# A change to a kernel

A Trainium2 kernel in raw Bass. Each change is traced through the code before it is run; then its result is given, and at the end why.

## The inputs

From the reference program:

~~~python
kernel_name = 'mk_dlrm_tower_d1_rec_r8_42eb0e'
~~~

The reference program's inputs, by name, type and shape:

~~~text
dense_ctx: float32 [512, 16]
ids: int32 [512, 39]
tbl_0: float32 [125000, 16]
tbl_1: float32 [12500, 16]
tbl_2: float32 [1250, 16]
tbl_3: float32 [1000, 16]
tbl_4: float32 [1250, 16]
tbl_5: float32 [1000, 16]
tbl_6: float32 [125000, 16]
tbl_7: float32 [1250, 16]
tbl_8: float32 [1250, 16]
tbl_9: float32 [125000, 16]
tbl_10: float32 [125000, 16]
tbl_11: float32 [12500, 16]
tbl_12: float32 [1250, 16]
tbl_13: float32 [125000, 16]
tbl_14: float32 [1000, 16]
tbl_15: float32 [125000, 16]
tbl_16: float32 [1250, 16]
tbl_17: float32 [1000, 16]
tbl_18: float32 [1250, 16]
tbl_19: float32 [1250, 16]
tbl_20: float32 [1000, 16]
tbl_21: float32 [1250, 16]
tbl_22: float32 [1000, 16]
tbl_23: float32 [125000, 16]
tbl_24: float32 [125000, 16]
tbl_25: float32 [1250, 16]
tbl_26: float32 [1250, 16]
tbl_27: float32 [125000, 16]
tbl_28: float32 [1000, 16]
tbl_29: float32 [125000, 16]
tbl_30: float32 [1250, 16]
tbl_31: float32 [1000, 16]
tbl_32: float32 [1250, 16]
tbl_33: float32 [1000, 16]
tbl_34: float32 [1250, 16]
tbl_35: float32 [125000, 16]
tbl_36: float32 [125000, 16]
tbl_37: float32 [1250, 16]
tbl_38: float32 [1250, 16]
W_top1: float32 [272, 512]
b_top1: float32 [512]
W_top2: float32 [512, 256]
b_top2: float32 [256]
W_top3: float32 [256, 1]
L0_rec_W0: float32 [1, 1521, 128]
L0_rec_W1: float32 [1, 4992, 128]
~~~

## The kernel

This version passes the check below. Parts that the changes do not touch are left out, as marked.

~~~python
from contextlib import ExitStack
import concourse.bass as bass
from concourse import mybir
F32 = mybir.dt.float32
BF16 = mybir.dt.bfloat16
F16 = mybir.dt.float16
F32R = mybir.dt.float32r
I32 = mybir.dt.int32
U8 = mybir.dt.uint8
ACT = mybir.ActivationFunctionType
ALU = mybir.AluOpType
B, M, D = 512, 39, 16
H = 128
CH = 128
NCH = B // CH
BB = 32
NB = CH // BB
GB = 8
NG = BB // GB
COLS = BB * D
P3 = 3 * M
PAIRS = M * (M + 1) // 2
NT = -(-PAIRS // 128)
FULL = NT - 1
LEFT = PAIRS - 128 * FULL
ROWS = [128] * FULL + [96]
DVE_ROUNDS = (1, 3, 5)
ACT_TO = [n - sum(m < n for m in DVE_ROUNDS) for n in range(NT + 1)]
DVE_TO = [n - ACT_TO[n] for n in range(NT + 1)]
LAG = 2
LAG1 = 4
CUTS = (0, 32, 39)
# ... lines 33 to 39 stand in the diff
HALF = D * QB
XBUFS = 3
K = NCH * NB
TILES = NT * K
RING = 4
RING2 = 8
HOT = 5
LATER = 4
DENSE, F1, F2 = 16, 512, 256
M1, M2 = F1 // 128, F2 // 128
SP = 125
VOCAB = [125000, 12500, 1250, 1000, 1250, 1000, 125000, 1250, 1250, 125000, 125000, 12500, 1250, 125000, 1000, 125000,
         1250, 1000, 1250, 1250, 1000, 1250, 1000, 125000, 125000, 1250, 1250, 125000, 1000, 125000, 1250, 1000, 1250,
         1000, 1250, 125000, 125000, 1250, 1250]
ORDER = [f for v in (1250, 1000) for f in range(M) if VOCAB[f] == v] + [f for f in range(M) if VOCAB[f] > 1250]
SETS = [(0, 8, 10), (8, 8, 10), (16, 9, 8)]
# ... lines 56 to 63 stand in the diff
ACT_FIELDS = 5
def build_tower(nc, ids, tables, pair_w_a, pair_w_b, touches, select, w1, w_top1, w_dense, w_top2, b_top2, w_top3,
                dense_t, ident_b, ident_f, own_row, ident_h, row_ids, small_tables, y):
    with ExitStack() as ctx:
        def sb(name, shape, dt=F32):
            return ctx.enter_context(nc.sbuf_tensor(name, shape, dt))
        def bank(name):
            return ctx.enter_context(nc.psum_tensor(name, [128, 512], F32))
# ... lines 72 to 77 stand in the diff
        odd = sb("odd", [128, NCH, NS], I32)
# ... lines 79 to 89 stand in the diff
        bt2 = sb("bt2", [128, M2])
        wt3 = sb("wt3", [128, M2])
        dense_sb = sb("dense_sb", [128, B])
        dense_h1 = sb("dense_h1", [128, M1, B - CH])
        idb = sb("idb", [128, 128], BF16)
# ... lines 95 to 101 stand in the diff
        xblk = sb("xblk", [128, XBUFS, NG, QB, MO])
        with ExitStack() as early:
            def sb_early(name, shape, dt=F32):
                return early.enter_context(nc.sbuf_tensor(name, shape, dt))
            wa = sb_early("wa", [128, NT, H])
# ... lines 107 to 128 stand in the diff
        x1_banks = [bank("x1_bank0"), bank("x1_bank1")]
        g_bank = [bank("g_bank0"), bank("g_bank1")]
        misc_bank = bank("misc_bank")
        h1_banks = ([turn_bank] * M1, [pair_bank[0], pair_bank[1], x1_banks[1], misc_bank])
        h2_banks = ([turn_bank] * M2, [turn_bank, g_bank[0]])
        y_bank = (turn_bank, g_bank[1])
        dense_bank = [g_bank[0], g_bank[1], x1_banks[1], turn_bank]
        id_bank = [turn_bank, x1_banks[0], g_bank[1], misc_bank]
        later_id_bank = [g_bank[0], x1_banks[1]]
        look_bank = [(pair_bank[0], pair_bank[1]), (g_bank[0], turn_bank), (x1_banks[0], g_bank[1])]
# ... lines 139 to 146 left out
        tab_in = [sem(f"tab_in{n}") for n in range(len(SETS))]
# ... lines 148 to 152 left out
        looked_ok = sem("looked_ok")
        picked = sem("picked")
# ... lines 155 to 162 left out
        dense_dve = sem("dense_dve")
        dense_act = sem("dense_act")
        h1_sum = sem("h1_sum")
        gathered = [[sem(f"gathered{c}_{p}") for p in range(len(SPLIT_AT) if c else 1)] for c in range(NCH)]
# ... lines 167 to 169 left out
        split_done = sem("split_done")
# ... lines 171 to 185 left out
        xblk_done = sem("xblk_done")
        l1_done = sem("l1_done")
        later_spread = sem("later_spread")
        later_ids_ok = sem("later_ids_ok")
# ... lines 190 to 193 left out
        x1_done = sem("x1_done")
        g_mm = sem("g_mm")
        g_act = sem("g_act")
        g_dve = sem("g_dve")
# ... lines 198 to 206 left out
        def wait(eng, s, value):
            if value > 0:
                eng.wait_ge(s, value)
# ... lines 210 to 216 left out
        def pieces(c):
            return len(PIECES) + c * len(SPLIT_AT)
        def wait_whole(eng, c, f1):
            if c == 0 or PARTS[c]:
                eng.wait_ge(words_done, lookups(c) if c or f1 == M else sum(f + w <= f1 for f, w, _ in SETS))
# ... lines 222 to 225 left out
            elif f1 == M:
                eng.wait_ge(gathered[0][0], gathers(0))
        def piece(c, f1):
            return pieces(c - 1) + CUTS.index(f1) if c else [end for _, end in PIECES].index(f1) + 1
        def piece_of(c, f):
            return [f < end for end in CUTS[1:]].index(True) if c else 0
        def rows_before(n):
            return sum(PAIRS_OF[:n])
        def halved(bank):
            return bank[0:SP, :].bitcast(F16)
        def bank_fields(n):
            w = SETS[n][1]
            m = -(-w // 2)
            return (look_bank[n][0], 0, m), (look_bank[n][1], m, w - m)
        def looked_rows(bank, fields, row):
            return bank[:, 0:fields * 2 * E].rearrange("b (f r e) -> b f r e", r=2, e=E)[:, :, row, :]
        def nth(c, part):
            return sum(PARTS[:c]) + part
        def picks(c, part):
# ... lines 245 to 252 stand in the diff
            return len(SETS) + sum(parts > 0 for parts in PARTS[:c + 1])
        def gathers(c):
            return 16 * (M - first_gathered(c))
        def turn_banks(c):
            return (x1_banks[0], misc_bank, pair_bank[0]) if c else (turn_bank, misc_bank, pair_bank[0])
        def turned_x(c, part):
            d0, d1 = TURNS[part]
            return (x3[:, c % 2, :, d0:d1, :].rearrange("p g d b -> p d g b"),
                    turn_banks(c)[part][0:P3, 0:(d1 - d0) * CH // 2].bitcast(BF16).rearrange(
                        "p (d g b) -> p d g b", g=NB * NG * 2, b=QB))
        def ended(k):
            return (k + 1) % NB == 0 and (k + 1) // NB in SEAMS
        def block_rows(k):
            return x3[:, k // NB % 2, k % NB * NG * 2:(k % NB + 1) * NG * 2, :, :].rearrange("p g d b -> p (g d b)")
        def hi(n):
            return prod_hi[0:ROWS[n % NT], n % RING2, :]
        def lo(n):
            return prod_lo[:, n % RING2, :] if n % NT < FULL else prod_hi[32:64, n % RING2, :]
        def g_cols(k, pair, half):
            b0 = (k % NB) * BB + pair * 2 * GB
            return g_sb[:, k // NB % 2, :, b0:b0 + 2 * GB].rearrange("p i (g h b) -> p i g h b", g=2, b=QB)[:, :, :, half, :]
# ... lines 274 to 279 stand in the diff
        def x1_halves(k):
            return (slice(0, COLS // 2), slice(COLS // 2, COLS)) if k == K - 1 else (slice(0, COLS),)
        block = ctx.enter_context(nc.Block())
        @block.sync
        def _(sp):
            sp.dma_start(ids_sb[:, :], ids).then_inc(ids_in, 16)
            sp.dma_start(eye_h[:, :], ident_h).then_inc(eye_in, 16)
            sp.dma_start(row_id[:, :, :], row_ids).then_inc(row_id_in, 16)
            sp.dma_start(own[:, :], own_row).then_inc(own_in, 16)
            for n, (f0, w, rows) in enumerate(SETS):
                for at in (slice(0, 112), slice(112, SP)):
# ... lines 291 to 298 left out
            sp.dma_start(dense_sb[:, :], dense_t).then_inc(dense_in, 16)
            sp.wait_ge(gathered[0][0], gathers(0))
            sp.dma_start(idf[:, :], ident_f).then_inc(idf_in, 16)
            for k in range(3):
                sp.wait_ge(xblk_done, k + 1)
                if k == 0:
                    sp.wait_ge(touched, 1)
                    sp.wait_ge(looked_up, len(SETS))
# ... lines 307 to 314 left out
            sp.wait_ge(y_kept, NCH)
            sp.dma_start(y, y_sb[:, :]).then_inc(y_out, 16)
            sp.wait_ge(y_out, 16)
        @block.gpsimd
        def _(pool):
            pool.wait_ge(ids_in, 16)
            for c in range(NCH):
                for f in range(first_gathered(c), M):
                    at = (c * M + f) * D
                    pool.indirect_dma_start(
                        out=emb[:, at:at + D], out_offset=None, in_=tables[f],
                        in_offset=bass.IndirectOffsetOnAxis(ap=ids_sb[:, c * M + f:c * M + f + 1], axis=0),
                    ).then_inc(gathered[c][piece_of(c, f)], 16)
        @block.tensor
        def _(pe):
            def turn(c, part):
# ... lines 331 to 336 stand in the diff
                    mm = pe.transpose(out[:, d - d0, :], parts[:, d, :, :].rearrange("b q i -> b (q i)"), idb[:, :])
                mm.then_inc(turned, 1)
            def select_pair(n):
                k, t = divmod(n, NT)
                if n % (NT * NB) == 0:
                    pe.wait_ge(x3_a, 2 * (k // NB + 1))
                    pe.wait_ge(x3_b, k // NB + 1)
                wait(pe, sq_done, n - 1)
                pe.matmul(pair_bank[n % 2][0:ROWS[t], :], sel[:, t, 0:ROWS[t]], block_rows(k),
                          start=True, stop=True).then_inc(pair_sel, 1)
# ... lines 347 to 352 stand in the diff
                mm.then_inc(xt_done, 1)
            def layer1(n):
                k, t = divmod(n, NT)
# ... lines 356 to 366 stand in the diff
                    pe.matmul(x1_banks[k % 2][:, :], pair_w_hi[p, t, :], lo(n), start=False, stop=False)
                    mm = pe.matmul(x1_banks[k % 2][:, :], pair_w_lo[p, t, :], hi(n), start=False, stop=False)
# ... lines 369 to 374 stand in the diff
                    mm = pe.transpose(turned_x1(k)[:, g * H:(g + 1) * H], x1h[:, g * 128:(g + 1) * 128], idf[:, :])
                mm.then_inc(x1_turned, 1)
            def contract_d(k, pair):
                if k == 0 and pair == 0:
# ... lines 379 to 390 stand in the diff
                        rows = slice(half * HALF, (half + 1) * HALF)
# ... lines 392 to 405 stand in the diff
                    c = [s < LATER * sum(PARTS[:n + 1]) for n in range(NCH)].index(True)
                    f = s - LATER * sum(PARTS[:c])
                    mm = pe.transpose(halved(bank)[:, s % 8 * CH:(s % 8 + 1) * CH],
                                      half_h[:, c, f:f + 1].to_broadcast([128, SP]), eye_h[:, :])
                mm.then_inc(later_spread, 1)
            def layer2(c, i0, i1):
                if i0 == 0:
                    pe.wait_ge(g_act, 2 * NB * (c + 1))
                    pe.wait_ge(g_dve, 2 * NB * (c + 1))
                    wait(pe, y_kept, c)
                for i in range(i0, i1):
                    mm = pe.matmul(turn_bank[:, 0:CH], w1_sb[:, i, :], g_sb[:, c % 2, i, :], start=(i == 0), stop=(i == M - 1))
                if i1 == M:
                    mm.then_inc(z2_mm, 1)
            def columns(banks, m):
                return banks[m][:, m * CH:(m + 1) * CH]
            def h1_part(c, m, part, last=False):
                cols = slice(m * 128, (m + 1) * 128)
                w, rows = ((wtd[:, cols], dense_sb[:, c * CH:(c + 1) * CH]), (wt1[:, 0, cols], g_sb[:, c % 2, M, :]),
                           (wt1[:, 1, cols], z2[:, :]))[part]
# ... lines 426 to 429 left out
            def mlp1(c):
                pe.wait_ge(z2_done, c + 1)
                for m in range(M1):
                    for part in (1, 2):
                        mm = h1_part(c, m, part)
                    mm.then_inc(h1_mm, 1)
            def last_mlp1():
                for m in range(M1):
                    h1_part(NCH - 1, m, 1, True)
                pe.wait_ge(z2_done, NCH)
                for m in range(M1):
                    h1_part(NCH - 1, m, 2, True).then_inc(h1_mm, 1)
            def mlp2(c, last=False):
                if not last:
                    pe.wait_ge(h1_done, M1 * (c + 1))
                for m in range(M2):
                    for q in range(M1):
                        if last and m == 0:
                            pe.wait_ge(h1_done, M1 * c + q + 1)
                        mm = pe.matmul(columns(h2_banks[last], m), wt2[:, q, m * 128:(m + 1) * 128], h1[:, q, :],
                                       start=(q == 0), stop=(q == M1 - 1))
                    mm.then_inc(h2_mm, 1)
            def mlp3(c, last=False):
                if not last:
                    pe.wait_ge(h2_done, M2 * (c + 1))
                for q in range(M2):
                    if last:
                        pe.wait_ge(h2_done, M2 * c + q + 1)
                    mm = pe.matmul(y_bank[last][0:1, 0:CH], wt3[:, q:q + 1], h2[:, q, :], start=(q == 0),
                                   stop=(q == M2 - 1))
                mm.then_inc(y_mm, 1)
            def seam(c):
# ... lines 462 to 469 stand in the diff
                pe.wait_ge(xblk_done, k)
                turn(c, 1)
                pe.wait_ge(sq_done, n - 1)
                turn(c, 2)
                contract_d(k - 1, 1)
# ... lines 475 to 482 left out
            def step(n):
                c, j, t = n // (NT * NB), n // NT % NB, n % NT
                m = n - LAG1
                k, u = divmod(m, NT)
                if c in SEAMS and j == 0 and t < LAG1:
# ... lines 488 to 490 left out
                late = 1 <= c < NCH and j == 0
                if late and t == 0:
                    layer1(m)
                    layer1(m + 1)
                    pe.wait_ge(x1_done, n // NT - 1)
                    turn(c, 0)
                    pe.wait_ge(xblk_done, n // NT)
# ... lines 498 to 500 left out
                    layer1(m + 2)
                if n < TILES:
                    select_pair(n)
                if m >= 0 and (not late or t >= LAG1):
# ... lines 505 to 528 stand in the diff
                    layer2(c - 1, 3 * t, 3 * t + 3)
                if j == 3 and c >= 1 and t < 6 and c not in SEAMS:
                    layer2(c - 1, 21 + 3 * t, 24 + 3 * t)
                if j == 0 and c >= 2 and t == 2:
                    mlp1(c - 2)
# ... lines 534 to 539 left out
            for f in range(NS):
                mm = pe.transpose(halved(id_bank[f // 8])[:, f % 8 * CH:(f % 8 + 1) * CH],
                                  half_h[:, 0, f:f + 1].to_broadcast([128, SP]), eye_h[:, :])
                if f % 8 == 7 or f == NS - 1:
                    mm.then_inc(id_spread, 1)
                if f == 7:
                    for q in range(HEAD_SLOTS // 8):
                        spread_later(q, later_id_bank[q])
            for n in range(len(SETS)):
                pe.wait_ge(tab_hi, n + 1)
                pe.wait_ge(tab_low, n + 1)
                if n == 1:
                    pe.wait_ge(later_ids_ok, 1)
# ... lines 553 to 555 left out
                for r in range(PAIRS_OF[n]):
                    pe.wait_ge(onehot_done, rows_before(n) + r + 1)
                    for bank, first, fields in bank_fields(n):
                        for f in range(fields):
                            rows = tab_parts[n][:, first + f, 2 * r:2 * r + 2, :, :]
                            mm = pe.matmul(bank[:, f * 2 * E:(f + 1) * 2 * E], onehot[n][:, r, first + f, :],
                                           rows.rearrange("p r q d -> p (r q d)"), start=(r == 0 and f == 0),
                                           stop=(r == PAIRS_OF[n] - 1 and f == fields - 1))
                mm.then_inc(looked_up, 1)
            pe.wait_ge(later_ids_ok, HEAD_SLOTS // 8)
            pe.wait_ge(pair_w_in, 48)
            for w_pair in (wa, wb):
                for t in range(NT):
                    mm = pe.matmul(x1_banks[1][0:M, 0:H], touch[0:ROWS[t], t, :], w_pair[0:ROWS[t], t, :],
                                   start=(w_pair is wa and t == 0), stop=(w_pair is wb and t == NT - 1))
            mm.then_inc(touched, 1)
            pe.wait_ge(small_in, 32)
            pe.wait_ge(picked, len(SETS))
# ... lines 574 to 603 left out
            for m in range(M1):
                if m == M1 - 1:
                    pe.wait_ge(g_act, 2 * K)
# ... lines 607 to 612 left out
        def _(dve):
            def split_rest(c, f0=0, f1=M):
                fields = slice(f0 * D, f1 * D)
                wait_whole(dve, c, f1)
                wait(dve, split_mid, pieces(c - 1) if c else 0)
                x = emb[:, c * M * D + f0 * D:c * M * D + f1 * D]
                dve.tensor_tensor(rest[:, fields], x, upper(x), ALU.subtract).then_inc(split_left, 1)
            def split_lo(c, f0=0, f1=M):
                fields = slice(f0 * D, f1 * D)
                dve.wait_ge(split_left, piece(c, f1))
                wait(dve, turned, len(TURNS) * c)
                dve.tensor_tensor(parts[:, :, 2, f0:f1], by_d(rest[:, fields]), by_d(upper(rest[:, fields])),
                                  ALU.subtract).then_inc(split_done, 1)
            def halve_ids():
# ... lines 627 to 630 left out
                dve.tensor_copy(half_h[:, :, :], half_i[:, :, :]).then_inc(half_ok, 1)
                dve.tensor_scalar(odd[:, :, :], small, 1, None, ALU.bitwise_and).then_inc(odd_ok, 1)
            def one_hot(n):
                w = SETS[n][1]
                dve.wait_ge(id_spread, n + 1 if w == 8 else n + 2)
                for r in range(PAIRS_OF[n]):
                    for f0 in range(0, w, 8):
                        f1 = min(f0 + 8, w)
                        last = dve.tensor_scalar(onehot[n][:, r, f0:f1, :].rearrange("p w b -> p (w b)"),
                                                 halved(id_bank[n + f0 // 8])[:, 0:(f1 - f0) * CH], row_id[:, n, r:r + 1],
                                                 None, ALU.is_equal)
                    last.then_inc(onehot_done, 1)
            def keep_low_rest():
                dve.wait_ge(tab_in[2], 32)
                dve.tensor_copy(tab_parts[2][:, ACT_FIELDS:, :, 1:3, :].rearrange("p f r q d -> p (f r) q d"),
                                low_bytes(tab[2][:, ACT_FIELDS:, :, :])).then_inc(tab_low_rest, 1)
            def pick(n):
                dve.wait_ge(odd_ok, 1)
                dve.wait_ge(looked_ok, n + 1)
                for bank, first, fields in bank_fields(n):
                    f0 = SETS[n][0] + first
                    last = dve.copy_predicated(looked[:, f0:f0 + fields, :, :].rearrange("b f q d -> b f (q d)"),
                                               odd[:, 0, f0:f0 + fields].unsqueeze(2).to_broadcast([128, fields, E]),
                                               looked_rows(bank, fields, 1))
# ... lines 655 to 664 stand in the diff
                dve.wait_ge(picked, picks(c, PARTS[c] - 1) if c else n + 1)
                low, words_in = (later_low[:, 0:w * D], later_looked[:, 0:w, :, :]) if c else (
                    low_word[:, f0 * D:(f0 + w) * D], looked[:, f0:f0 + w, :, :])
                dve.scalar_tensor_tensor(low.rearrange("b (f d) -> b f d", d=D), words_in[:, :, 2, :], 256.0,
                                         words_in[:, :, 1, :], ALU.mult, ALU.add).then_inc(low_ok, 1)
                dve.wait_ge(low_ok, done)
                at = (c * M + f0) * D
                dve.tensor_tensor(emb[:, at:at + w * D].bitcast(I32).rearrange("b (f d) -> b f d", d=D),
                                  words_in[:, :, 0, :].bitcast(I32), low.rearrange("b (f d) -> b f d", d=D),
                                  ALU.bitwise_or).then_inc(words_done, 1)
            def keep_turned(c):
                for part in (0, 2):
                    dve.wait_ge(turned, len(TURNS) * c + part + 1)
                    dve.tensor_copy(*turned_x(c, part)).then_inc(x3_a, 1)
            def later_one_hot(c, part, r):
                at = HOT * nth(c, part) + r
                s = LATER * nth(c, part)
                dve.wait_ge(later_ids_ok, s // 8 + 1)
                wait(dve, later_row, at + 1 - HOT)
                dve.tensor_scalar(later_hot[:, r, :, :].rearrange("p w b -> p (w b)"),
                                  later_ids[:, s:s + LATER, :].rearrange("p w b -> p (w b)"),
                                  row_id[:, 0, r:r + 1], None, ALU.is_equal).then_inc(later_hot_done, 1)
            def round_hi(n):
                k, t = divmod(n, NT)
                dve.wait_ge(sq_done, n + 1)
                wait(dve, l1_done, n + 1 - RING2)
                dve.tensor_copy(hi(n), prod[0:ROWS[t], n % RING, :]).then_inc(hi_dve, 1)
            def take_lo(n):
# ... lines 693 to 697 left out
                wait(dve, l1_done, n + 1 - RING2)
                rows = slice(0, 128) if t < FULL else slice(32, 64)
# ... lines 700 to 706 left out
            def spread_x(k):
                dve.wait_ge(xt_done, k + 1)
                wait(dve, g_mm, 2 * (k - XBUFS + 1))
                x_turned = misc_bank[:, 0:NG * MO].rearrange("p (g i) -> p g i", g=NG)[:, :, 0:M]
                dve.tensor_tensor(xblk[:, k % XBUFS, :, :, 0:M], x_turned.unsqueeze(2).to_broadcast([128, NG, QB, M]),
                                  own[:, :].unsqueeze(1).unsqueeze(3).to_broadcast([128, NG, QB, M]),
                                  ALU.mult).then_inc(xblk_done, 1)
            def keep_g(k, pair):
                dve.wait_ge(g_mm, 2 * k + pair + 1)
                dve.tensor_copy(g_cols(k, pair, 1), g_bank_cols(k, pair, 1)).then_inc(g_dve, 1)
            def relu1(c, last=False):
                if last:
                    for m in range(M1):
                        dve.wait_ge(h1_mm, M1 * c + m + 1)
                        dve.tensor_scalar(h1[:, m, :], h1_banks[1][m][:, m * CH:(m + 1) * CH], 0.0, None,
                                          ALU.max).then_inc(h1_done, 1)
                    return
                dve.wait_ge(dense_act, 2)
                dve.wait_ge(dense_dve, 2)
                dve.wait_ge(h1_mm, M1 * (c + 1))
                dve.tensor_tensor(h1[:, :, :], turn_bank[:, :].rearrange("p (m b) -> p m b", m=M1),
                                  dense_h1[:, :, c * CH:(c + 1) * CH], ALU.add).then_inc(h1_sum, 1)
                dve.wait_ge(h1_sum, c + 1)
                dve.tensor_scalar(h1[:, :, :], h1[:, :, :], 0.0, None, ALU.max).then_inc(h1_done, M1)
            def step(n):
                c, j, t = n // (NT * NB), n // NT % NB, n % NT
                k = n // NT
                splits = j == 3 and c + 1 < NCH
                looks = PARTS[c + 1] if c + 1 < NCH else 0
                seam = c in SEAMS and j == 0
                if c >= 1 and j == 0 and t == 0:
                    keep_turned(c)
                    if seam:
                        keep_g(k - 1, 1)
# ... lines 741 to 759 stand in the diff
                        split_rest(c + 1, CUTS[p], CUTS[p + 1])
                    if splits and t == SPLIT_AT[p] + 1:
                        split_lo(c + 1, CUTS[p], CUTS[p + 1])
                if splits and t == NT - 1:
                    take_lo(n - 1)
                    if c + 1 in SEAMS:
                        take_lo(n)
                        keep_g(k - 1, 0)
                        keep_g(k - 1, 1)
                    split_rest(c + 1, *CUTS[-2:])
                    split_lo(c + 1, *CUTS[-2:])
                    if c + 1 in SEAMS:
                        keep_g(k, 0)
            def keep_dense(m):
                dve.wait_ge(dense_mm, m + 1)
                dve.tensor_copy(dense_h1[:, m, :], dense_bank[m][:, 0:B - CH]).then_inc(dense_dve, 1)
            halve_ids()
            dve.wait_ge(row_id_in, 16)
            for n in range(len(SETS)):
                one_hot(n)
            dve.wait_ge(own_in, 16)
            dve.tensor_copy(xblk[:, :, :, :, M].rearrange("p a g b -> p (a g) b"),
                            own[:, :].unsqueeze(1).to_broadcast([128, XBUFS * NG, QB])).then_inc(xblk_ones, 1)
            keep_low_rest()
            dve.wait_ge(pair_w_in, 48)
            dve.tensor_tensor(pair_w[:, :, :], wa[:, :, :], wb[:, :, :], ALU.add).then_inc(pair_w_sum, 1)
# ... lines 786 to 798 left out
            dve.tensor_tensor(pair_w[0:M, 0, :], pair_w[0:M, 0, :], x1_banks[1][0:M, 0:H],
# ... lines 800 to 803 left out
            dve.scalar_tensor_tensor(pair_w_lo[:, :, :], pair_w[:, 0:FULL, :], 0.5, pair_w_hi[:, 0:FULL, :], ALU.mult,
                                     ALU.subtract)
            dve.scalar_tensor_tensor(pair_w_hi[64:96, FULL, :], pair_w[64:96, FULL, :], 0.5, pair_w_hi[64:96, FULL, :],
                                     ALU.mult, ALU.subtract).then_inc(pair_w_split, 1)
            keep_dense(1)
            for n in range(NB * NT):
                step(n)
            dve.wait_ge(mlp_in, 16 * 4)
            for n in range(NB * NT, TILES):
                step(n)
# ... lines 814 to 821 stand in the diff
        @block.scalar
        def _(act):
            def keep_turned(c):
                act.wait_ge(turned, len(TURNS) * c + 2)
                act.activation(*turned_x(c, 1), ACT.Copy).then_inc(x3_b, 1)
            def split_first(c, f0=0, f1=M):
                wait_whole(act, c, f1)
                wait(act, turned, len(TURNS) * c)
                act.activation(parts[:, :, 0, f0:f1],
                               by_d(upper(emb[:, c * M * D + f0 * D:c * M * D + f1 * D])), ACT.Copy).then_inc(split_first_done, 1)
            def split_second(c, f0=0, f1=M):
                act.wait_ge(split_left, piece(c, f1))
                wait(act, turned, len(TURNS) * c)
                act.activation(parts[:, :, 1, f0:f1],
                               by_d(upper(rest[:, f0 * D:f1 * D])), ACT.Copy).then_inc(split_mid, 1)
            def square(n):
                t = n % NT
                act.wait_ge(pair_sel, n + 1)
                wait(act, lo_done, n + 1 - RING)
                act.activation(prod[0:ROWS[t], n % RING, :], pair_bank[n % 2][0:ROWS[t], :], ACT.Square).then_inc(sq_done, 1)
            def round_hi(n):
                act.wait_ge(sq_done, n + 1)
                wait(act, l1_done, n + 1 - RING2)
                act.activation(hi(n), prod[0:ROWS[n % NT], n % RING, :], ACT.Copy).then_inc(hi_act, 1)
# ... lines 846 to 852 left out
            def keep_x1h(k):
                act.wait_ge(l1_done, NT * (k + 1))
                wait(act, x1_turned, k)
                for cols in x1_halves(k):
                    act.activation(x1h[:, cols], x1_banks[k % 2][:, cols], ACT.Copy).then_inc(x1_kept, 1)
            def keep_x1(k):
                act.wait_ge(x1_turned, k + 1)
                wait(act, g_mm, 2 * k)
                for cols in x1_halves(k):
                    act.activation(x1_t[:, cols], turned_x1(k)[:, cols], ACT.Copy).then_inc(x1_done, 1)
            def keep_g(k, pair):
                act.wait_ge(g_mm, 2 * k + pair + 1)
                act.activation(g_cols(k, pair, 0), g_bank_cols(k, pair, 0), ACT.Copy).then_inc(g_act, 1)
            def keep_z2(c):
                act.wait_ge(z2_mm, c + 1)
                act.activation(z2[:, :], turn_bank[:, 0:CH], ACT.Copy).then_inc(z2_done, 1)
            def relu2(c, last=False):
                for m in range(M2):
                    act.wait_ge(h2_mm, M2 * c + (m + 1 if last else M2))
                    act.activation(h2[:, m, :], h2_banks[last][m][:, m * CH:(m + 1) * CH], ACT.Relu,
                                   bias=bt2[:, m:m + 1]).then_inc(h2_done, 1)
            def keep_y(c, last=False):
                act.wait_ge(y_mm, c + 1)
                act.activation(y_sb[:, c * CH:(c + 1) * CH], y_bank[last][0:1, 0:CH], ACT.Copy).then_inc(y_kept, 1)
            def keep_later_ids(q, bank):
                act.wait_ge(later_spread, q + 1)
                s0, s1 = 8 * q, min(8 * q + 8, SLOTS)
                act.activation(later_ids[:, s0:s1, :].rearrange("p w b -> p (w b)"), halved(bank)[:, 0:(s1 - s0) * CH],
                               ACT.Copy).then_inc(later_ids_ok, 1)
            def step(n):
# ... lines 883 to 903 stand in the diff
                if t == 1 and j == 1 and c >= 2:
# ... lines 905 to 912 stand in the diff
                    if splits and t == SPLIT_AT[p] + 1:
                        split_second(c + 1, CUTS[p], CUTS[p + 1])
                if splits and t == NT - 1:
# ... lines 916 to 923 stand in the diff
                    if c + 1 in SEAMS:
                        keep_g(k, 0)
                    else:
                        round_hi(n)
            def keep_dense(m):
                act.wait_ge(dense_mm, m + 1)
                act.activation(dense_h1[:, m, :], dense_bank[m][:, 0:B - CH], ACT.Copy).then_inc(dense_act, 1)
            def keep_table(n):
                act.wait_ge(tab_in[n], 32)
                f, r = SETS[n][1:]
                act.activation(tab_parts[n][:, :, :, 0, :].rearrange("p f r d -> p (f r) d"),
                               upper(tab[n][:, :, :, :].rearrange("p f r d -> p (f r d)")).rearrange("p (n d) -> p n d", d=D),
                               ACT.Copy).then_inc(tab_hi, 1)
                mine = slice(0, f if n < 2 else ACT_FIELDS)
                act.activation(tab_parts[n][:, mine, :, 1:3, :].rearrange("p f r q d -> p (f r) q d"),
                               low_bytes(tab[n][:, mine, :, :]), ACT.Copy).then_inc(tab_low, 1)
            def keep_looked_up(n):
                act.wait_ge(looked_up, n + 1)
                for bank, first, fields in bank_fields(n):
                    f0 = SETS[n][0] + first
                    last = act.activation(looked[:, f0:f0 + fields, :, :].rearrange("b f q d -> b f (q d)"),
                                          looked_rows(bank, fields, 0), ACT.Copy)
# ... lines 946 to 955 stand in the diff
            keep_table(1)
            keep_looked_up(0)
            keep_table(2)
            keep_looked_up(1)
            keep_looked_up(2)
            for f0, f1 in PIECES:
                split_first(0, f0, f1)
                split_second(0, f0, f1)
            act.wait_ge(pair_w_done, 1)
            act.activation(pair_w_hi[:, :, :], pair_w[:, :, :], ACT.Copy, scale=0.5).then_inc(pair_w_split, 1)
# ... lines 966 to 971 left out
            for n in range(LAG1 + 1, NB * NT):
                step(n)
            act.wait_ge(mlp_in, 16 * 4)
            for n in range(NB * NT, TILES):
                step(n)
# ... lines 977 to 984 stand in the diff
            keep_g(K - 1, 1)
            keep_y(NCH - 2)
            keep_z2(NCH - 1)
            relu2(NCH - 1, True)
            keep_y(NCH - 1, True)
# ... lines 990 to 1050 left out
~~~

## The check

Each version is built for the chip and then run in the instruction-level simulator with its race detector on. The run must end, and the outputs must be finite and agree with the reference within bounds. A version can fail by a data race, a semaphore race, a deadlock, NaN or inf, wrong values, a read of memory that it has not written, or a refusal by the build. The simulator fills memory that was never written with NaN and refuses most reads of bytes that still belong to an earlier tile. The race detector takes semaphore waits and drains, with what follows from them, as order. Queue order serves between TensorE's matmuls and transposes, except in the row-tile case below; on another engine it does not order a compute instruction's write after an earlier compute instruction's read, whatever the distance. It also counts as data races, when nothing orders them, two engines on one PSUM bank and 32-partition quadrant, reads included; two matmuls from different row tiles of one tiling mode into one bank and quadrant; and two Pool instructions in which different Q7 cores both read or both write the same 16 partitions, the cores being counted from each operand's start partition. A wait on an engine's compute instruction covers its earlier compute instructions. Most reads of SBUF or PSUM bytes last written under another tensor's name are refused, padding included.

## Change 1, to the kernel above

~~~diff
--- before.py
+++ after.py
@@ -33,7 +33,10 @@
 SEAMS = (1,)
 SPLIT_AT = (4, 6)
 TURNS = ((0, 5), (5, 11), (11, 16))
-G_AT = (3, 6)
+G_AT = 4
+G_KEPT = 2
+XT_AT = 3
+SPREAD_AT = 4
 MO = M + 1
 QB = GB // 2
 QC = MO * QB
@@ -56,8 +59,8 @@
 PAIRS_OF = [rows // 2 for _, _, rows in SETS]
 E = 3 * 16
 NS = 25
-PARTS = (0, 3, 2, 2)
-LATE_AT = (NT + 1, NT + 3)
+PARTS = (0, 2, 2, 0)
+LOOK_AT = 4
 SLOTS = LATER * sum(PARTS)
 HEAD_SLOTS = 16
 PIECES = ((0, 16), (16, NS), (NS, M))
@@ -72,6 +75,7 @@
         def sem(name):
             return ctx.enter_context(nc.semaphore(name))
         ids_sb = sb("ids_sb", [128, NCH * M], I32)
+        pair_w = sb("pair_w", [128, NT, H])
         pair_w_hi = sb("pair_w_hi", [128, NT, H], F32R)
         pair_w_lo = sb("pair_w_lo", [128, FULL, H], F32R)
         sel = sb("sel", [P3, NT, 128], BF16)
@@ -79,11 +83,9 @@
         later_ids = sb("later_ids", [SP, SLOTS, CH], F16)
         row_id = sb("row_id", [SP, len(SETS), max(PAIRS_OF)])
         tab_parts0 = sb("tab_parts0", [SP, 8, 10, 3, D], BF16)
-        tab_parts1 = sb("tab_parts1", [SP, 8, 10, 3, D], BF16)
-        half_h = sb("half_h", [128, NCH, NS], F16)
-        eye_h = sb("eye_h", [128, 128], F16)
         later_hot = sb("later_hot", [SP, HOT, LATER, CH], BF16)
-        later_low = sb("later_low", [128, LATER * max(PARTS) * D], I32)
+        later_looked = sb("later_looked", [128, 8, 3, D])
+        later_low = sb("later_low", [128, 8 * D], I32)
         wt1 = sb("wt1", [128, 2, F1])
         wtd = sb("wtd", [128, F1])
         wt2 = sb("wt2", [128, M1, F2])
@@ -95,7 +97,6 @@
         idf = sb("idf", [128, 128])
         emb = sb("emb", [128, NCH * M * D])
         rest = sb("rest", [128, M * D])
-        later_looked = rest[:, 0:LATER * max(PARTS) * E].rearrange("b (f q d) -> b f q d", q=3, d=D)
         parts = sb("parts", [128, D, 3, M], BF16)
         x3 = sb("x3", [P3, 2, NB * NG * 2, D, QB], BF16)
         own = sb("own", [128, QB])
@@ -107,22 +108,23 @@
             wb = sb_early("wb", [128, NT, H])
             touch = sb_early("touch", [128, NT, M])
             half_i = sb_early("half_i", [128, NCH, NS], I32)
+            half_h = sb_early("half_h", [128, NCH, NS], F16)
+            eye_h = sb_early("eye_h", [128, 128], F16)
             looked = sb_early("looked", [128, NS, 3, D])
             low_word = sb_early("low_word", [128, NS * D], I32)
             tab = [sb_early(f"tab{n}", [SP, w, rows, D]) for n, (_, w, rows) in enumerate(SETS)]
-            tab_parts = [tab_parts0, tab_parts1, sb_early("tab_parts2", [SP, *SETS[2][1:], 3, D], BF16)]
+            tab_parts = [tab_parts0] + [sb_early(f"tab_parts{n}", [SP, *SETS[n][1:], 3, D], BF16) for n in (1, 2)]
             onehot = [sb_early(f"onehot{n}", [SP, PAIRS_OF[n], SETS[n][1], CH], BF16) for n in range(len(SETS))]
-            pair_w = sb_early("pair_w", [128, NT, H])
         prod = sb("prod", [128, RING, COLS])
         prod_hi = sb("prod_hi", [128, RING2, COLS], F32R)
         prod_lo = sb("prod_lo", [128, RING2, COLS], F32R)
         g_sb = sb("g_sb", [128, 2, MO, CH])
         x1h = sb("x1h", [H, COLS])
         x1_t = sb("x1_t", [128, NG * H])
-        z2 = emb[:, 0:CH]
-        h1 = emb[:, CH:CH + F1].rearrange("p (m b) -> p m b", m=M1)
-        y_sb = emb[0:1, CH + F1:CH + F1 + B]
-        h2 = dense_sb[:, 0:M2 * CH].rearrange("p (m b) -> p m b", m=M2)
+        z2 = sb("z2", [128, CH])
+        h1 = sb("h1", [128, M1, CH])
+        h2 = sb("h2", [128, M2, CH])
+        y_sb = sb("y_sb", [1, B])
         w1_sb = sb("w1_sb", [128, M, H])
         pair_bank = [bank("pair_bank0"), bank("pair_bank1")]
         turn_bank = bank("turn_bank")
@@ -245,8 +247,19 @@
             return len(SETS) + nth(c, part) + 1
         def first_gathered(c):
             return LATER * PARTS[c] if c else NS
-        def later_bank(part):
-            return x1_banks[(part + 1) % 2]
+        def look_step(c, part):
+            return ((c - 1) * NB + part + (c > 1)) * NT + LOOK_AT
+        def look_at(n):
+            return [(c, part) for c in range(1, NCH) for part in range(PARTS[c]) if look_step(c, part) == n]
+        def looks_ahead_of(n):
+            return sum(look_step(c, part) < n for c in range(1, NCH) for part in range(PARTS[c]))
+        def hot_at(n):
+            return [(c, part, r) for c in range(1, NCH) for part in range(PARTS[c]) for r in range(HOT)
+                    if max(look_step(c, part) - 6 + r, 0) == n]
+        def later_cols(f):
+            return g_bank[f // 2][:, f % 2 * 2 * E:(f % 2 + 1) * 2 * E]
+        def later_rows(half, row):
+            return looked_rows(g_bank[half], 2, row)
         def turned_x1(k):
             return x1_banks[0 if k == K - 1 else k % 2]
         def lookups(c):
@@ -274,6 +287,8 @@
         def g_out(k, pair, half):
             if k == K - 1 and pair == 1:
                 return (turned_x1(k) if half else misc_bank)[:, 0:2 * QC]
+            if pair == 1 and not ended(k):
+                return x1_banks[k % 2][:, 0:2 * QC] if half else misc_bank[:, QC:3 * QC]
             return g_bank[half][:, 0:2 * QC]
         def g_bank_cols(k, pair, half):
             return g_out(k, pair, half).rearrange("p (g b i) -> p i g b", g=2, b=QB)
@@ -331,6 +346,11 @@
                 pe.wait_ge(split_first_done, pieces(c))
                 pe.wait_ge(split_mid, pieces(c))
                 pe.wait_ge(split_done, pieces(c))
+                kept = 2 * (c * NB - (1 if c in SEAMS else 2))
+                if c and part == 0:
+                    pe.wait_ge(g_dve, kept)
+                if c and part == 1:
+                    pe.wait_ge(g_act, kept)
                 d0, d1 = TURNS[part]
                 out = turn_banks(c)[part][0:P3, :].bitcast(BF16).rearrange("p (d b) -> p d b", b=CH)
                 for d in range(d0, d1):
@@ -347,6 +367,7 @@
             def turn_x(k):
                 wait(pe, xblk_done, k)
                 pe.wait_ge(x3_b, k // NB + 1)
+                wait(pe, g_act, 2 * (k - 1))
                 for g in range(NG):
                     mm = pe.matmul(misc_bank[:, g * MO:g * MO + M], block_rows(k)[:, g * H:(g + 1) * H],
                                    sel[:, 0, 0:M], start=True, stop=True)
@@ -356,11 +377,9 @@
                 pe.wait_ge(lo_done, n + 1)
                 if t == 0:
                     wait(pe, x1_done, k - 1)
+                    wait(pe, g_dve, 2 * (k - 1))
                     if k == 1:
                         pe.wait_ge(dense_act, 2)
-                    c, j = divmod(k, NB)
-                    if c + 1 < NCH and 1 <= j <= PARTS[c + 1]:
-                        pe.wait_ge(picked, picks(c + 1, j - 1))
                 p = slice(0, ROWS[t])
                 mm = pe.matmul(x1_banks[k % 2][:, :], pair_w_hi[p, t, :], hi(n), start=(t == 0), stop=(t == FULL))
                 if t < FULL:
@@ -369,6 +388,8 @@
                 mm.then_inc(l1_done, 1)
             def turn_x1(k):
                 pe.wait_ge(x1_kept, k + 1)
+                if k == K - 1:
+                    pe.wait_ge(g_dve, 2 * k)
                 for g in range(NG):
                     if k == K - 1 and g == NG // 2:
                         pe.wait_ge(x1_kept, K + 1)
@@ -379,12 +400,15 @@
                     pe.wait_ge(dense_dve, 2)
                 if pair == 0:
                     pe.wait_ge(x1_done, k + 1)
-                    pe.wait_ge(xblk_done, k + 1)
-                if k == K - 1 and pair == 1:
+                    pe.wait_ge(xblk_done, min(k + 2, K))
+                    pe.wait_ge(picked, len(SETS) + looks_ahead_of((k + 2) * NT))
+                    wait(pe, g_act, 2 * k)
+                    wait(pe, g_dve, 2 * k)
+                elif k == K - 1:
                     pe.wait_ge(x1_done, K + 1)
-                else:
-                    wait(pe, g_act, 2 * k + pair)
-                    wait(pe, g_dve, 2 * k + pair)
+                elif ended(k):
+                    pe.wait_ge(g_act, 2 * k + 1)
+                    pe.wait_ge(g_dve, 2 * k + 1)
                 for at in range(2):
                     g = 2 * pair + at
                     for half in range(2):
@@ -392,14 +416,18 @@
                         mm = pe.matmul(g_out(k, pair, half)[:, at * QC:(at + 1) * QC], x1_t[rows, g * H:(g + 1) * H],
                                        xblk[rows, k % XBUFS, g, :, :].rearrange("p b i -> p (b i)"), start=True, stop=True)
                 mm.then_inc(g_mm, 1)
-            def look_up_later(c, part, r0, r1):
-                for r in range(r0, r1):
+            def look_up_later(c, part):
+                pe.wait_ge(picked, len(SETS) + nth(c, part))
+                pe.wait_ge(dense_dve, 2)
+                wait(pe, g_act, 2 * (look_step(c, part) // NT - 1))
+                wait(pe, g_dve, 2 * (look_step(c, part) // NT - 1))
+                for r in range(HOT):
                     pe.wait_ge(later_hot_done, HOT * nth(c, part) + r + 1)
                     for f in range(LATER):
                         rows = tab_parts[part // 2][:, LATER * (part % 2) + f, 2 * r:2 * r + 2, :, :]
-                        mm = pe.matmul(later_bank(part)[:, f * 2 * E:(f + 1) * 2 * E], later_hot[:, r, f, :],
-                                       rows.rearrange("p r q d -> p (r q d)"), start=(r == 0 and f == 0),
-                                       stop=(r == HOT - 1 and f == LATER - 1))
+                        mm = pe.matmul(later_cols(f), later_hot[:, r, f, :],
+                                       rows.rearrange("p r q d -> p (r q d)"), start=(r == 0 and f % 2 == 0),
+                                       stop=(r == HOT - 1 and f % 2 == 1))
                     mm.then_inc(later_row, 1)
             def spread_later(q, bank):
                 for s in range(8 * q, min(8 * q + 8, SLOTS)):
@@ -462,8 +490,9 @@
                 n, k = c * NB * NT, c * NB
                 for m in range(n - LAG1, n):
                     layer1(m)
-                    if m % NT in G_AT:
-                        contract_d(k - 2, G_AT.index(m % NT))
+                    if m % NT == G_AT:
+                        contract_d(k - 2, 0)
+                        contract_d(k - 2, 1)
                 turn_x1(k - 1)
                 contract_d(k - 1, 0)
                 turn(c, 0)
@@ -505,24 +534,17 @@
                     layer1(m)
                 if late and t == 1:
                     layer1(m + 2)
-                if t == 0 and n < TILES:
+                if t == XT_AT and n < TILES:
                     turn_x(n // NT)
                 if u == 0 and k >= 1 and not ended(k - 1):
                     turn_x1(k - 1)
-                if u in G_AT and k >= 1 and not ended(k - 1):
-                    contract_d(k - 1, G_AT.index(u))
+                if u == G_AT and k >= 1 and not ended(k - 1):
+                    contract_d(k - 1, 0)
+                    contract_d(k - 1, 1)
                 if n >= TILES:
                     return
-                if n in LATE_AT:
-                    pe.wait_ge(dense_act, 2)
-                    pe.wait_ge(later_ids_ok, HEAD_SLOTS // 8 + LATE_AT.index(n))
-                    spread_later(HEAD_SLOTS // 8 + LATE_AT.index(n), turn_bank)
-                if c + 1 < NCH:
-                    if j < PARTS[c + 1] and t == NT - 1:
-                        wait(pe, x1_done, n // NT)
-                        look_up_later(c + 1, j, 0, 2)
-                    if 1 <= j <= PARTS[c + 1] and t < 2:
-                        look_up_later(c + 1, j - 1, 2 * t + 2, min(2 * t + 4, HOT))
+                for part in look_at(n):
+                    look_up_later(*part)
                 if c in SEAMS and 13 + 3 * (NT * j + t - LAG1) < M:
                     layer2(c - 1, 13 + 3 * (NT * j + t - LAG1), min(16 + 3 * (NT * j + t - LAG1), M))
                 if j == 2 and c >= 1 and c not in SEAMS:
@@ -655,10 +677,12 @@
                 last.then_inc(picked, 1)
             def pick_later(c, part):
                 dve.wait_ge(looked_ok, picks(c, part))
-                f0 = LATER * part
-                dve.copy_predicated(later_looked[:, f0:f0 + LATER, :, :].rearrange("b f q d -> b f (q d)"),
-                                    odd[:, c, f0:f0 + LATER].unsqueeze(2).to_broadcast([128, LATER, E]),
-                                    looked_rows(later_bank(part), LATER, 1)).then_inc(picked, 1)
+                for half in range(2):
+                    f0 = LATER * part + 2 * half
+                    last = dve.copy_predicated(later_looked[:, f0:f0 + 2, :, :].rearrange("b f q d -> b f (q d)"),
+                                               odd[:, c, f0:f0 + 2].unsqueeze(2).to_broadcast([128, 2, E]),
+                                               later_rows(half, 1))
+                last.then_inc(picked, 1)
             def words(n, c=0):
                 f0, w = (0, LATER * PARTS[c]) if c else SETS[n][:2]
                 done = lookups(c) if c else n + 1
@@ -741,19 +765,18 @@
                     else:
                         take_lo(n - 1)
                 tile(n)
-                if 1 <= j <= looks and t == 2:
-                    pick_later(c + 1, j - 1)
-                if t == 2:
-                    spread_x(k)
-                if t == 1 and k >= 2 and not ended(k - 1) and not ended(k - 2):
+                for part in look_at(n - 1):
+                    pick_later(*part)
+                if t == G_KEPT and k >= 2 and not ended(k - 1) and not ended(k - 2):
                     keep_g(k - 2, 0)
+                    keep_g(k - 2, 1)
                 if j == 0 and c >= 2 and t == 4:
                     relu1(c - 2)
-                if t == 4 and k >= 2 and not ended(k - 1) and not ended(k - 2):
-                    keep_g(k - 2, 1)
-                if j < looks and t >= 2:
-                    later_one_hot(c + 1, j, t - 2)
-                if looks and j == looks and t == 3:
+                if t == SPREAD_AT:
+                    spread_x(k)
+                for part in hot_at(n):
+                    later_one_hot(*part)
+                if look_at(n - 2) and look_at(n - 2)[0][1] == looks - 1:
                     words(0, c + 1)
                 for p in range(len(SPLIT_AT) - 1):
                     if splits and t == SPLIT_AT[p]:
@@ -814,8 +837,8 @@
             tile(TILES)
             tile(TILES + 1)
             keep_g(K - 2, 0)
+            keep_g(K - 2, 1)
             relu1(NCH - 2)
-            keep_g(K - 2, 1)
             keep_g(K - 1, 0)
             keep_g(K - 1, 1)
             relu1(NCH - 1, True)
@@ -883,21 +906,19 @@
                 c, j, t = n // (NT * NB), n // NT % NB, n % NT
                 k = n // NT
                 splits = j == 3 and c + 1 < NCH
-                looks = PARTS[c + 1] if c + 1 < NCH else 0
                 if t == 0 and j == 0 and c >= 2:
                     keep_z2(c - 2)
                 if c >= 1 and j == 0 and t == 0:
                     keep_turned(c)
                     if c in SEAMS:
                         keep_g(k - 1, 1)
-                if t == 2 and 1 <= j <= looks:
-                    keep_looked_later(c + 1, j - 1)
+                for part in look_at(n - 1):
+                    keep_looked_later(*part)
                 tile(n)
                 if t == 3 and k >= 1 and not ended(k - 1):
                     keep_x1h(k - 1)
-                if t == 1 and k >= 2 and not ended(k - 1) and not ended(k - 2):
+                if t == G_KEPT and k >= 2 and not ended(k - 1) and not ended(k - 2):
                     keep_g(k - 2, 0)
-                if t == 4 and k >= 2 and not ended(k - 1) and not ended(k - 2):
                     keep_g(k - 2, 1)
                 if t == 5 and k >= 1 and not ended(k - 1):
                     keep_x1(k - 1)
@@ -905,8 +926,6 @@
                     relu2(c - 2)
                 if t == 4 and j == 1 and c >= 2:
                     keep_y(c - 2)
-                if n - 1 in LATE_AT:
-                    keep_later_ids(HEAD_SLOTS // 8 + LATE_AT.index(n - 1), turn_bank)
                 for p in range(len(SPLIT_AT) - 1):
                     if splits and t == SPLIT_AT[p]:
                         split_first(c + 1, CUTS[p], CUTS[p + 1])
@@ -916,8 +935,8 @@
                     if c + 1 in SEAMS:
                         round_hi(n)
                         keep_g(k - 1, 0)
+                        keep_g(k - 1, 1)
                         keep_x1h(k)
-                        keep_g(k - 1, 1)
                         keep_x1(k)
                     split_first(c + 1, *CUTS[-2:])
                     split_second(c + 1, *CUTS[-2:])
@@ -946,10 +965,11 @@
                 last.then_inc(looked_ok, 1)
             def keep_looked_later(c, part):
                 act.wait_ge(later_row, HOT * (nth(c, part) + 1))
-                act.wait_ge(split_done, pieces(c - 1))
-                f0 = LATER * part
-                act.activation(later_looked[:, f0:f0 + LATER, :, :].rearrange("b f q d -> b f (q d)"),
-                               looked_rows(later_bank(part), LATER, 0), ACT.Copy).then_inc(looked_ok, 1)
+                for half in range(2):
+                    f0 = LATER * part + 2 * half
+                    last = act.activation(later_looked[:, f0:f0 + 2, :, :].rearrange("b f q d -> b f (q d)"),
+                                          later_rows(half, 0), ACT.Copy)
+                last.then_inc(looked_ok, 1)
             for q in range(HEAD_SLOTS // 8):
                 keep_later_ids(q, later_id_bank[q])
             keep_table(0)
@@ -977,8 +997,8 @@
             tile(TILES)
             keep_z2(NCH - 2)
             keep_g(K - 2, 0)
+            keep_g(K - 2, 1)
             keep_x1h(K - 1)
-            keep_g(K - 2, 1)
             keep_x1(K - 1)
             relu2(NCH - 2)
             keep_g(K - 1, 0)
~~~

### Trace

1. The diff, hunk by hunk.
- Constants: `G_AT = 4`, `G_KEPT = 2`, `XT_AT = 3`, `SPREAD_AT = 4`; `PARTS = (0, 2, 2, 0)`, so `SLOTS` = 16 = `HEAD_SLOTS`.
- SBUF: `pair_w` becomes persistent; `tab_parts1`, `half_h`, `eye_h` become early; `later_looked`, `z2`, `h1`, `h2`, `y_sb` get their own tensors.
- Helpers: `look_step`, `look_at`, `looks_ahead_of`, `hot_at`, `later_cols`, `later_rows` (both g banks).
- `g_out`: pair 1 goes to `misc_bank[:, 160:480]` and `x1_banks[k % 2][:, 0:320]` unless `ended(k)` or `k == K - 1`.
- PE: new waits in `turn`, `turn_x`, `layer1`, `turn_x1`, `contract_d`; both pairs are issued together; `look_up_later` is rewritten; `seam` and `step` are re-timed.
- DVE and ACT: `pick_later`, `keep_looked_later` and `keep_g` are re-timed; `spread_x` moves to t = 4; the late id spreading goes.

2. Numbers: PAIRS = 780, NT = 7, NB = 4, K = 16, TILES = 112, QC = 160. `SEAMS = (1,)`, so `ended(k)` holds only for k = 3. Look steps are 4, 11, 39, 46.

3. Space. Persistent tensors ahead of the early block: ids 624, `pair_w` with hi and lo 10240, sel 1792, odd 400, later_ids 4096, row_id 60, tab_parts0 7680, later_hot 5120, later_looked and later_low 2048, wt1/wtd/wt2 10240, bt2/wt3 16, dense_sb and dense_h1 8192, idb/idf 768, emb 9984, rest 2496, parts 3744, x3 8192, own 16, xblk 7680: about 83 KB. The early block is about 75 KB. The later block is 111616 bytes with `w1_sb`. The peak is about 195 KB of about 208 KiB, so there is room.

4. Does a later lookup read the freed `tab_parts1`? `part` is 0 or 1, so `tab_parts[part // 2]` is always `tab_parts0`, with fields 0 to 7. `half_h` and `eye_h` are read only by the head transposes, since slots 0 to 15 are all spread there. The PE issues those before `select_pair(0)`, and ACT's first square waits on `pair_sel`. Closed.

5. Slots: `later_one_hot` waits `s // 8 + 1` with s = 0, 4, 8, 12, at most 2. The head `keep_later_ids` gives 2. The removed late spreads are not missed.

6. Lookup banks, first trip n = 4: the PE waits `dense_dve` 2 and `later_hot_done` 1 to 5. `hot_at` gives r = 0, 1, 2 at step 0, r = 3 at step 1 and r = 4 at step 2, so DVE produces them before its `spread_x(0)`. Each g bank gets one start, at r = 0 with f = 0 or f = 2, so neither opening clears the other's group. ACT then reads (`later_row` 5), and DVE picks after `looked_ok`. `contract_d(0, 0)`, at n = 15, waits `picked >= 3 + looks_ahead_of(14)` = 5, which covers steps 4 and 11. Closed.

7. Is `later_looked` overwritten for c = 2 before DVE has read it for c = 1, now that the `split_done` wait is gone? ACT's `split_first(1, ...)` waits in `wait_whole` on `words_done >= lookups(1)`, and `words(0, 1)` increments that after its reads. ACT reaches step 40 only after that. Closed.

8. `contract_d` in ordinary trips. For k = 0, `u == G_AT` with layer k = 1 gives m = 11, n = 15. The wait is `xblk_done >= min(0 + 2, 16)` = 2, so `spread_x(1)`, whose `turn_x(1)` the PE issued at n = 10. It guards pair 1's write to `misc_bank`, which `spread_x(1)` reads. Then `turn_x(2)` at n = 17 waits `g_act >= 2`, met by ACT's `keep_g(0, 0)` and `keep_g(0, 1)` at step 16. `layer1(14)` waits `g_dve >= 2` for `x1_banks[0]`. These trips close.

9. The seam at n = 28, with c = 1 and k = 4. The loop covers m = 24 to 27. At m = 25, m % 7 = 4 and the PE issues `contract_d(2, 0)`, `contract_d(2, 1)`. The wait is `xblk_done >= 4`. `turn_x(3)` was issued at n = 24, and DVE's `spread_x(3)` belongs to step 25. This one can be met.

10. Next come `turn_x1(3)` and `contract_d(k - 1, 0)`, which is `contract_d(3, 0)`. It takes `if pair == 0:` and executes `pe.wait_ge(xblk_done, min(k + 2, K))` with k = 3, so it waits for 5. Who makes the fifth increment? In the printed code only `spread_x` increments `xblk_done`, once per k; the column of ones uses `xblk_ones`. The fifth is `spread_x(4)`, which starts with `dve.wait_ge(xt_done, 5)`.

11. Can `xt_done` reach 5 by then? It is incremented by `turn_x`, called under `if t == XT_AT and n < TILES`: n = 3, 10, 17, 24, then 31. Four have been issued, and the fifth comes three steps after the seam on the same PE stream.

12. Could an unseen line (475 to 482, 488 to 490) issue `turn_x(4)` sooner? `turn_x(4)` waits `x3_b >= 4 // 4 + 1` = 2. The second `x3_b` is ACT's `keep_turned(1)`, which waits `turned >= 3 * 1 + 2` = 5. That needs `turn(1, 1)`, printed in `seam` after `contract_d(k - 1, 0)`, `turn(c, 0)` and `pe.wait_ge(xblk_done, k)`. So an earlier `turn_x(4)` would itself block the PE, and a later one stands behind the blocked wait.

13. The loop is closed: PE `contract_d(3, 0)` needs `spread_x(4)`; that needs `turn_x(4)`; that needs `x3_b` 2; that needs `turn(1, 1)`; that stands behind `contract_d(3, 0)` on the PE. The Trainium skill's tensor engine page limits PE reordering to pulling LDWEIGHTS ahead of MATMULs, with MATMULs in program order, so nothing passes the wait. The printed `pe.wait_ge(xblk_done, k)` with k = 4, standing later in the same seam, asks for one fewer.

14. Remaining places, briefly. Pair 1 of k = 3 goes to the g banks, with `ended(k)` waits of 7 on `g_act` and `g_dve`. The last trips: `contract_d(14, 0)` and `contract_d(15, 0)` wait `xblk_done` 16, which exists; `turn_x1(15)` waits `g_dve` 30 before it writes `x1_banks[0]`. `words(0, 1)` runs at step 13 and `words(0, 2)` at step 48, each after its second pick. No earlier fault was found in these.

15. Weighing: the bank, slot and space questions met before n = 28 close. The wait for the fifth `xblk_done` at the seam is met on every schedule and cannot be satisfied. The forecast is a hang at the c = 1 seam.

Verdict before the run: it deadlocks (chance of passing: 3 in 100).

### Result

The version deadlocked.

~~~text
DeadlockException: Deadlock detected!
simulate(): machine quiescent with 7 timeline(s) still parked — deadlock:
  Core 0: PE waits for DVE, DVE waits for PE.
  Core 0: PE is stuck at I-976 (EventSemaphore, just before kernel.py:416): xblk_done (Sem155) is 4 and must be >= 5. DVE I-2500 (TensorTensor, kernel.py:735) would add 1, but comes 16 instructions after I-2475, where DVE is stuck; 11 more instructions would add to it.
  Core 0: DVE is stuck at I-2475 (TensorCopy, kernel.py:740): g_mm (Sem164) is 6 and must be >= 7. PE I-981 (Matmult, kernel.py:416) would add 1, but comes 5 instructions after I-976, where PE is stuck; 25 more instructions would add to it.
  Core 0: ACT is stuck at I-3253 (Activation, kernel.py:888): g_mm (Sem164) is 6 and must be >= 7. PE I-981 (Matmult, kernel.py:416) would add 1, but comes 5 instructions after I-976, where PE is stuck; 25 more instructions would add to it.
  Core 0: SP is stuck at I-84 (DMACopy, kernel.py:331): y_kept (Sem174) is 0 and must be >= 4. ACT I-3518 (Activation, kernel.py:899) would add 1, but comes 171 instructions after I-3253, where ACT is stuck; 3 more instructions would add to it.
  Core 0: PL is stuck at I-3861 (EventSemaphore, just after kernel.py:339): barrier_Pool_Activation_PE_DVE_SP_gather (Sem96) is 0 and must be >= 4. ACT I-3852 (Drain, just after kernel.py:899) would add 1, but comes 382 instructions after I-3253, where ACT is stuck; 3 more instructions would add to it.
~~~

## Trying a fix

Steps 10 to 13 found this fault. The PE's wait for `xblk_done` 5 with 4 present is `contract_d(3, 0)`; DVE and ACT, waiting for `g_mm` 7, are downstream of it. A repair can ask for only `k + 1` where `ended(k)` holds, since pair 1 then leaves `misc_bank` alone.

~~~diff
--- before.py
+++ after.py
@@ -401,5 +401,5 @@
                 if pair == 0:
                     pe.wait_ge(x1_done, k + 1)
-                    pe.wait_ge(xblk_done, min(k + 2, K))
+                    pe.wait_ge(xblk_done, k + 1 if ended(k) else min(k + 2, K))
                     pe.wait_ge(picked, len(SETS) + looks_ahead_of((k + 2) * NT))
                     wait(pe, g_act, 2 * k)
~~~

Only k = 3 changes: its wait becomes 4, given by `spread_x(3)` at step 25, and its products go to the g banks. The following turns wait for `g_dve` 6, `g_act` 6 and `xblk_done` 4, all reachable. At n = 43 the ordinary wait for 6 is fed by `turn_x(5)` at n = 38. No space changes. The risk is a second fault, hidden so far, in the lookups at 39 and 46, the turn at n = 56 or the tail; the printed waits there close. Chance of passing: 84 in 100.

The patched version passed the check.

The pass confirms the cause and shows that no second fault stood behind it in this check; the patched version was not run on a chip. The patch cures the fault: for k = 3 it drops a wait that guarded nothing, because pair 1 of that trip does not write `misc_bank`. All other trips keep `min(k + 2, K)`, so it gives up no part of the change. No other place needs mending. DVE is not merely downstream of the PE's wait, as was said before the run: the message names PE and DVE as waiting for each other, and DVE is the engine that owes the fifth `xblk_done`.

## Why change 1 failed

The deciding rule is the code's own wait arithmetic: a count is reachable only if its producer does not itself stand behind the waiting engine. Before the change the line asked `pe.wait_ge(xblk_done, k + 1)`, which at the seam is 4 and is met. The higher count guards only pair 1's write to `misc_bank`, which `g_out` does not make for an ended k.

On a chip (not run) the same unsatisfiable wait would hang, which the Trainium skill's page on debugging hangs lists as a usual cause.

The trace in hindsight. One detail of step 11 is likely false: the fifth `turn_x` at n = 31. Lines 488 to 490 are left out, but if `step` did not return there for t < `LAG1`, the trip at n = 28 would issue `layer1(24)` a second time after the seam's loop. The step at t = 3 therefore likely never reaches `turn_x`, and the fifth call likely stands in the left-out lines. The verdict is unharmed, since step 12 covers those lines by argument. Steps 10 and 11 decided it, with the wait for 5 and the four `turn_x` calls before the seam.

Step 13 closes a longer loop, through `turn_x(4)`, `x3_b` 2 and `turn(1, 1)`. It stands in the code, but the message shows a shorter one that the trace did not name: DVE is already parked in `keep_g(3, 0)`, which waits for the products of the blocked `contract_d(3, 0)`, before it can reach `spread_x(4)`.

The trace named no second fault, and the patched version passed.

To carry over. When a wait is raised to require the next iteration's producer, evaluate it at special trips such as a seam, where the consumer runs earlier, and check that the producing engine does not first wait on that consumer.
